# A change to a kernel

A Trainium2 kernel in raw Bass. Each change is traced through the code before it is run; then its result is given, and at the end why.

## The inputs

From the reference program:

~~~python
kernel_name = 'mk_lm_tower_d2_tok_ids256_r4_1a3ced'
~~~

The reference program's inputs, by name, type and shape:

~~~text
x: int32 [8, 512]
L0_tok_emb_byte: float32 [64, 64]
L0_tok_hash_tables: float32 [4, 1024, 64]
L0_tok_Wq: float32 [64, 64]
L0_tok_bq: float32 [64]
L0_tok_conv_w: float32 [64, 1, 4]
L0_tok_conv_b: float32 [64]
L0_tok_Win: float32 [132, 128]
L0_tok_b_in: float32 [128]
L0_tok_Wg: float32 [128, 32]
L0_tok_bg: float32 [32]
L0_tok_Wi: float32 [128, 32]
L0_tok_bi: float32 [32]
L0_tok_Wo: float32 [32, 128]
L0_tok_bo: float32 [128]
L0_tok_ln_g: float32 [128]
L0_tok_ln_b: float32 [128]
L0_tok_mlp_w: float32 [3, 128, 128]
L0_tok_mlp_b: float32 [3, 128]
L0_tok_Wout: float32 [128, 64]
L0_tok_bout: float32 [64]
L0_attn_Wq: float32 [64, 64]
L0_attn_bq: float32 [64]
L0_attn_Wk: float32 [64, 64]
L0_attn_bk: float32 [64]
L0_attn_Wv: float32 [64, 64]
L0_attn_bv: float32 [64]
L0_attn_Wo: float32 [64, 64]
L0_attn_bo: float32 [64]
L0_attn_shift_logits: float32 [4, 4]
L0_attn_alibi_slope: float32 [4]
L0_ffn_W1: float32 [64, 256]
L0_ffn_b1: float32 [256]
L0_ffn_Wg: float32 [256, 8]
L0_ffn_bg: float32 [8]
L0_ffn_Wd: float32 [8, 256, 64]
L0_ffn_bd: float32 [8, 64]
L1_attn_Wqkv: float32 [64, 1536]
L1_attn_bqkv: float32 [1536]
L1_attn_W0: float32 [512, 64]
L1_attn_b0: float32 [64]
L1_ffn_Wq_pk: float32 [64, 512]
L1_ffn_pk_keys: float32 [2, 64, 8, 32]
L1_ffn_Wq: float32 [64, 512]
L1_ffn_keys_table: float32 [32768, 64]
L1_ffn_values_table: float32 [32768, 64]
L1_ffn_Wo: float32 [512, 64]
~~~

## The kernel

This version passes the check below. Parts that the changes do not touch are left out, as marked.

~~~python
from contextlib import ExitStack
import concourse.bass as bass
from concourse import mybir
F32 = mybir.dt.float32
BF16 = mybir.dt.bfloat16
I32 = mybir.dt.int32
U32 = mybir.dt.uint32
ALU = mybir.AluOpType
ACT = mybir.ActivationFunctionType
AX = mybir.AxisListType
P = 128
D = 64
B, T = 8, 512
NTOK = B * T
TT = T // P
# ... lines 16 to 18 left out
        self.eng, self.sem, self.n = eng, sem, 0
    def did(self, ins):
        ins.then_inc(self.sem, 1)
        self.n += 1
        return self.n
    def wait(self, n=None):
        self.eng.wait_ge(self.sem, self.n if n is None else n)
# ... lines 26 to 29 left out
def held(eng, sem, value, passed):
    eng.wait_ge(sem, value)
    eng.sem_inc(passed, 1)
def bc(ap, axis, n):
    a = ap.unsqueeze(axis)
    shape = list(a.shape)
    shape[axis] = n
    return a.broadcast_to(shape)
# ... lines 38 to 48 left out
        ins = dve.tensor_scalar(xn[:, t, :], x[:, t, :], moments[:, t, 0:1], std[:, t:t + 1], ALU.subtract, ALU.mult)
# ... lines 50 to 58 left out
E_TOK, H_TOK, S_TOK, KC, NM, NR = 64, 128, 32, 4, 4, 3
VOCAB, BASE, HASH_MOD = 64, 257, 1024
WINDOWS, MATCH_OFFSETS = (2, 4, 8, 16), (1, 2, 4, 8)
NW, WMAX, CHUNK = len(WINDOWS), 16, 32
# ... lines 63 to 83 left out
        def sb(name, shape, dt=F32):
            return ctx.enter_context(nc.sbuf_tensor("tok_" + name, shape, dt))
# ... lines 86 to 88 left out
        def sem(name):
            sems.append(ctx.enter_context(nc.semaphore("tok_" + name)))
            return sems[-1]
# ... lines 92 to 116 left out
        ident = sb("ident", [P, P])
# ... lines 118 to 207 left out
        R = range(2)
        chars = sb("chars", [VOCAB, 2, T], I32)
        shifted = sb("shifted", [NM, 2, T], I32)
        own = sb("own", [NM, 2, T], I32)
        idx_now = sb("idx_now", [P, 2, TT * NW], I32)
        rows = [sb(f"rows{b}", [P, TT, NW, E_TOK]) for b in R]
# ... lines 214 to 248 left out
        S = {n: sem(n) for n in names.split()}
        dve_steps, pool_passed, pe_passed = sem("dve_steps"), sem("pool_passed"), sem("pe_passed")
# ... lines 251 to 462 left out
FB = 2 * T - P
# ... lines 464 to 467 left out
STACK = len(QPARTS) * DH0
def shifted_attention(nc, w, h_in, h_out):
    with ExitStack() as ctx:
        def sb(name, shape, dt=F32):
            return ctx.enter_context(nc.sbuf_tensor("at0_" + name, shape, dt))
# ... lines 473 to 475 left out
        def sem(name):
            sems.append(ctx.enter_context(nc.semaphore("at0_" + name)))
            return sems[-1]
# ... lines 479 to 484 left out
        wo = sb("wo", [D + 1, D])
# ... lines 486 to 491 left out
        ident = sb("ident", [P, P])
# ... lines 493 to 496 left out
        bias = sb("bias", [P, HEADS0, NSH, FB])
# ... lines 498 to 508 left out
        rest = [sb(f"rest{k}", [STACK, T]) for k in range(2)]
# ... lines 510 to 513 left out
        prob = [sb(f"prob{k}", [P, NSH, T]) for k in range(2)]
        psum_p = [sb(f"psum_p{k}", [P, NSH // 2, T]) for k in range(3)]
        probT = [sb(f"probT{k}", [P, TT, P]) for k in range(2)]
        rowmax = [sb(f"rowmax{k}", [P, NSH // 2]) for k in range(2)]
        negmax = [sb(f"negmax{k}", [P, 1]) for k in range(2)]
# ... lines 519 to 526 left out
        ps_c = ps("ps_c", [P, T])
        ps_v = ps("ps_v", [P, T])
# ... lines 529 to 532 left out
        S = {n: sem(n) for n in names.split()}
        dve_steps, gp_steps = sem("dve_steps"), sem("gp_steps")
        dve_passed, pe_passed, sp_passed = sem("dve_passed"), sem("pe_passed"), sem("sp_passed")
# ... lines 536 to 629 left out
        with nc.Block() as block:
# ... lines 631 to 646 left out
            def _(dve):
# ... lines 648 to 668 left out
                def stacks(k, b, m):
                    dst = kS[b][m // 2][:, PAD0:] if m % 2 else qS[b][m // 2][:, :]
# ... lines 671 to 726 left out
                    dve.sem_inc(S["y_ready"], 1)
# ... lines 728 to 809 left out
            def _(pe):
# ... lines 811 to 833 left out
                def body(i, b, more):
# ... lines 835 to 852 left out
                    def values(u):
                        h = u % HEADS0
                        pe.wait_ge(S["pT_ready"], UNITS * i + u + 1)
                        if u >= 2:
                            pe.wait_ge(S["context_part"], UNITS * i + u - 1)
                        for t in range(TT):
                            mm = pe.matmul([ps_c, ps_v][u % 2][:, u * DH0:(u + 1) * DH0], probT[u % 2][:, t, :], vsum[b][:, t, h * DH0:(h + 1) * DH0],
                                           start=(t == 0), stop=(t == TT - 1))
                        mm.then_inc(S["ctx_ps"], 1)
# ... lines 862 to 885 left out
HEADS1 = 8
PAIRS = HEADS1 // 2
ROWS3 = 3 * NTOK
BD_PARTS = 3
def experts_and_projection(nc, w, w1_, h_in, h_out, qkvT):
    with ExitStack() as ctx:
        def sb(name, shape, dt=F32):
            return ctx.enter_context(nc.sbuf_tensor("exp_" + name, shape, dt))
# ... lines 894 to 896 left out
        def sem(name):
            sems.append(ctx.enter_context(nc.semaphore("exp_" + name)))
            return sems[-1]
        R = range(2)
# ... lines 901 to 912 left out
        ident = sb("ident", [P, P])
# ... lines 914 to 921 left out
        prob = sb("prob", [P, TT, EXPERTS])
# ... lines 923 to 926 left out
        best = sb("best", [P, TT])
# ... lines 928 to 930 left out
        rows = [sb(f"rows{f}", [P, T, 3]) for f in range(PAIRS)]
# ... lines 932 to 934 left out
        ps_r = [ps(f"ps_r{k}") for k in range(3)]
# ... lines 936 to 939 left out
        S = {n: sem(n) for n in names.split()}
        dve_steps, dve_passed, pe_passed, sp_passed = sem("dve_steps"), sem("dve_passed"), sem("pe_passed"), sem("sp_passed")
# ... lines 942 to 1000 left out
        with nc.Block() as block:
# ... lines 1002 to 1005 left out
                sp.sem_inc(S["y_stored"], 32)
# ... lines 1007 to 1033 left out
            def _(dve):
# ... lines 1035 to 1045 left out
                def first():
                    dve.sem_clear(dve_steps)
                    moment(0, 0)
                    normalised(0, 0)
                    transposed(0, xnT[0])
                    s.restart()
# ... lines 1052 to 1058 stand in the diff
                    s.did(dve.tensor_reduce(pmax[:, :], g, AX.X, ALU.max))
                    s.wait()
                    dve.tensor_tensor(prob[:, :, :], g, bc(pmax[:, :], 2, EXPERTS), ALU.subtract).then_inc(S["T_used"], 1)
                    dve.wait_ge(S["gates_exp"], k + 1)
                    s.did(dve.tensor_reduce(psum_e[:, :], prob[:, :, :], AX.X, ALU.add))
# ... lines 1064 to 1108 left out
                        dve.sem_inc(S["y_ready"], 1)
# ... lines 1110 to 1200 left out
HEADS2, NKEYS, DKEY, TOPK = 8, 64, 32, 16
NKV = NKEYS * NKEYS
GROUPS = 2 * HEADS2
LOW = -3.0e38
# ... lines 1205 to 1213 left out
CANDS = sum((e - a) * n for a, e, n in RUNS)
KV = 2 * D
GSLOTS = 5
UN = TT * HEADS2
class Round:
    def __init__(self, c):
        self.c = c
        self.par = c % 2
        self.dia = c < B - 1
        self.mix = 0 <= c < B
        self.cau = c >= 1
    def at(self, each, offset):
        return each * self.c + offset
    def chosen(self, t):
        return 0 <= 4 * self.c + t + 2 < B * TT
    def compared(self, t):
        return 0 <= 4 * self.c + t + 3 < B * TT
    def front_uses(self, t):
        if self.c < 0:
            return t + 3 * max(0, t - 1)
        each = 3 if not self.dia else 4
        return self.at(16, 13 + each * t)
def rounds(eng, body):
    for c in range(-1, B + 1):
        body(Round(c))
# ... lines 1239 to 1252 stand in the diff
            return ctx.enter_context(nc.sbuf_tensor("sq_" + name, shape, dt))
        def ps(name):
            return ctx.enter_context(nc.psum_tensor("sq_" + name, [P, 512], F32))
        sems = []
        def sem(name):
# ... lines 1258 to 1272 stand in the diff
        stats = sb("stats", [P, 6])
        moments = sb("moments", [P, 2])
# ... lines 1275 to 1280 left out
        wq = sb("wq", [D, HEADS2 * D])
        head_base_i = sb("head_base_i", [P, HEADS2], I32)
        head_base = sb("head_base", [P, HEADS2])
        cand_id_i = sb("cand_id_i", [P, CANDS], I32)
# ... lines 1285 to 1296 stand in the diff
        is_cand = [sb(f"is_cand{k}", [P, TOPK, CANDS]) for k in R]
        row_f = sb("row_f", [P, HEADS2, TOPK])
        row = [sb(f"row{b}", [P, HEADS2, TOPK], I32) for b in range(3)]
        weight = [sb(f"weight{b}", [P, HEADS2, TOPK]) for b in range(3)]
        wsum = sb("wsum", [P, HEADS2])
        rows = [sb(f"rows{k}", [P, TOPK, KV]) for k in range(GSLOTS)]
        qT = [sb(f"qT{b}", [P, PAIRS, T]) for b in R]
        kv = [sb(f"kv{b}", [P, TT, 2, HEADS2, D]) for b in R]
        future = sb("future", [P, P])
        wo = sb("wo", [P, PAIRS, D])
        c_x = sb("c_x", [P, TT, D])
        kT = sb("kT", [P, PAIRS, T])
        c_negmax, c_sums, c_inv = (sb("c_" + n, [P, UN]) for n in ("negmax", "sums", "inv"))
        prob = [sb(f"prob{k}", [P, T]) for k in R]
        probT = [sb(f"probT{k}", [P, T]) for k in R]
        out = [sb(f"out{k}", [P, HEADS2, D]) for k in R]
        outT = sb("outT", [P, PAIRS, P])
        y = sb("y", [P, TT, D])
        ps_d = [ps(f"ps_d{k}") for k in R]
        ps_v = ps("ps_v")
        ps_f = ps("ps_f")
        ps_c = [ps(f"ps_c{k}") for k in R]
# ... lines 1319 to 1329 stand in the diff
            @block.sync
            def _(sp):
                for dst, src in ((wpkT, "Wq_pkT"), (keysT, "keysT")):
                    sp.dma_start(dst[:, :, :], w2[src]).then_inc(loaded, 16)
# ... lines 1334 to 1354 left out
            def _(pe):
                pe.wait_ge(loaded, 32)
                for g in range(GROUPS):
                    if g == 8:
                        pe.wait_ge(dve_made, 1)
                    mm = pe.matmul(ps_f[0:D, (g % 8) * NKEYS:(g % 8 + 1) * NKEYS], wpkT[:, g, :], keysT[:, g, :], start=True, stop=True)
                    if g % 8 == 7:
                        mm.then_inc(pe_made, 1)
            @block.vector
# ... lines 1364 to 1369 stand in the diff
                for half in R:
                    dve.wait_ge(pe_made, half + 1)
                    dve.tensor_copy(wsim[:, half * 512:(half + 1) * 512], ps_f[0:D, :]).then_inc(dve_made, 1)
# ... lines 1373 to 1390 stand in the diff
                            sp.wait_ge(mid_stored[t], r.at(16, 16))
# ... lines 1392 to 1402 stand in the diff
                sp.wait_ge(S["y_stored"], 16 * (B + 1))
            @block.gpsimd
            def _(pool):
                def body(r):
# ... lines 1407 to 1413 stand in the diff
                            pool.indirect_dma_start(rows[r.at(UN, j) % GSLOTS][:, k, :], None, w2["table"],
                                                    bass.IndirectOffsetOnAxis(row[(4 * r.c + t) % 3][:, h, k:k + 1], 0)).then_inc(gathered[r.at(UN, j) % GSLOTS], 16)
                rounds(pool, body)
            @block.tensor
            def _(pe):
                pe.sem_inc(S["d_exp"], 2)
                pe.sem_inc(S["d_vals_used"], 1)
                pe.sem_inc(S["f_used"], 1)
                pe.sem_inc(S["c_scores"], 1)
                pe.sem_inc(S["c_probs"], 2)
                pe.sem_inc(S["t_used"], 1)
                pe.sem_inc(S["o_used"], 1)
                pe.sem_inc(S["mix_used"], 1)
# ... lines 1427 to 1439 stand in the diff
                        f = slice((h % 2) * D, (h % 2 + 1) * D)
# ... lines 1441 to 1474 stand in the diff
                            pe.wait_ge(S["d_vals_used"], r.at(TT, TT + (u + 1) // HEADS2 + 1))
                        pe.wait_ge(S["rows_weighted"], r.at(UN, u + 1))
                        slot = rows[r.at(UN, u) % GSLOTS]
                        for g in range(TOPK // 4):
                            mm = pe.matmul(ps_v[:, :], ident[:, :], slot[:, 4 * g:4 * g + 4, :].rearrange("p k c -> p (k c)"), start=(g == 0), stop=(g == TOPK // 4 - 1))
                        mm.then_inc(S["mix_ps"], 1)
                    if r.cau:
                        pe.wait_ge(S["q_ready"], r.at(TT, 0))
                        held(pe, S["kv_ready"], r.at(1, 0), pe_passed)
                        for f in range(PAIRS):
                            pe.wait_ge(S["t_used"], t_at(f + 1))
                            for t in range(TT):
                                mm = pe.transpose(ps_t[:, t * P:(t + 1) * P], kv[1 - r.par][:, t, 0, 2 * f:2 * f + 2, :].rearrange("p h c -> p (h c)"), ident[:, :])
                            mm.then_inc(S["t_ps"], 1)
# ... lines 1489 to 1497 stand in the diff
                        if r.cau:
                            if j + 1 < UN:
# ... lines 1500 to 1506 stand in the diff
                            pe.wait_ge(S["f_used"], r.front_uses(t) + h - 1)
                            if h < 4:
                                mm = pe.matmul(ps_f[:, :], x, wsim[:, (h - 2) * 512:(h - 1) * 512], start=True, stop=True)
                            else:
# ... lines 1511 to 1516 stand in the diff
                            pe.wait_ge(S["d_vals_used"], r.at(TT, TT + t + 1))
# ... lines 1518 to 1529 stand in the diff
            def _(act):
                def body(r):
                    def t_at(n):
                        return r.at(TUSES, n - TUSES)
                    if r.cau:
# ... lines 1535 to 1546 stand in the diff
                                w_ = (t + 1) * P
                                act.wait_ge(S["c_max"], r.at(UN, j + 1 - UN))
                                act.activation(prob[j % 2][:, 0:w_], ps_c[j % 2][:, 0:w_], ACT.Exp, bias=c_negmax[:, j:j + 1],
                                               accum_out=c_sums[:, j:j + 1]).then_inc(S["c_probs"], 1)
                            if 1 <= j <= UN:
# ... lines 1552 to 1559 stand in the diff
                            n = tile % TT
                            act.wait_ge(S["f_ps"], r.front_uses(t) + h - 1)
                            if h < 4:
                                if h == 2:
                                    act.wait_ge(S["sim_used"], tile + 1)
                                ins = act.activation(sim[tile % 2][:, (h - 2) * HEADS2:(h - 1) * HEADS2, :], ps_f[:, :].rearrange("p (g k) -> p g k", k=NKEYS), ACT.Copy)
# ... lines 1566 to 1568 left out
                                    act.sem_inc(S["sim_ready"], 1)
                            else:
                                past(act, S["c_scores"], r.at(UN, 8 * t + 1 - UN))
                                half = tile // TT % 2
                                act.activation(qT[half][:, :, n * P:(n + 1) * P], ps_f[:, :].rearrange("p (f t) -> p f t", t=P), ACT.Copy,
                                               scale=float(D) ** -0.5).then_inc(S["f_used"], 1)
                                act.wait_ge(S["f_used"], r.front_uses(t) + 4)
                                act.sem_inc(S["q_ready"], 1)
                        if j < UN and h == 6 and r.chosen(t):
# ... lines 1578 to 1580 left out
                            act.activation(wt[:, :, :], wt[:, :, :], ACT.Exp).then_inc(S["weight_exp"], 1)
                        if j < UN and h == 7 and r.dia:
                            a = d_attn[:, t * HEADS1:(t + 1) * HEADS1]
                            act.wait_ge(S["d_pre"], r.at(TT, TT + t + 1))
                            act.activation(a, a, ACT.Exp).then_inc(S["d_attn"], 1)
                            act.wait_ge(S["moments_ready"], r.at(TT, TT + t + 1))
# ... lines 1587 to 1594 stand in the diff
                                act.wait_ge(S["weight_ready"], r.at(TT, t + 1))
                            n = r.at(UN, j)
                            act.wait_ge(gathered[n % GSLOTS], 16 * TOPK * (n // GSLOTS + 1))
                            slot = rows[n % GSLOTS]
                            for k in range(TOPK):
                                ins = act.activation(slot[:, k, :], slot[:, k, :], ACT.Copy, scale=weight[(4 * r.c + t) % 3][:, h, k:k + 1])
                            ins.then_inc(S["rows_weighted"], 1)
                rounds(act, body)
            @block.vector
            def _(dve):
# ... lines 1605 to 1627 stand in the diff
                    dve.wait_ge(S["d_vals"], r.at(TT, TT + t + 1))
                    dve.tensor_tensor(weighted[:, :, :], ps_v[:, :].rearrange("p (h o) -> p h o", o=D), bc(d_attn[:, units], 2, D), ALU.mult).then_inc(S["d_vals_used"], 1)
                    dve.wait_ge(S["d_vals_used"], r.at(TT, TT + t + 2))
# ... lines 1631 to 1641 stand in the diff
                    dve.wait_ge(S["moments_ready"], r.at(TT, TT + t + 1))
                    dve.wait_ge(S["std_ready"], r.at(TT, TT + t + 1))
                    s.did(dve.reciprocal(std[:, :], std[:, :]))
                    past(dve, S["f_ps"], r.front_uses(t))
                    s.wait()
# ... lines 1647 to 1700 stand in the diff
                            s.wait()
                            dve.sem_inc(S["sim_used"], 1)
                    elif piece in (4, 5):
                        next8(range(8 * (piece - 4), 8 * (piece - 3)), top, top_at, sim_rest)
# ... lines 1705 to 1713 stand in the diff
                    elif piece in (10, 11, 12, 13):
                        s.wait()
# ... lines 1716 to 1722 stand in the diff
                        s.did(dve.reciprocal(wsum[:, :], wsum[:, :]))
                        s.wait()
                        dve.tensor_tensor(weight[b][:, :, :], weight[b][:, :, :], bc(wsum[:, :], 2, TOPK), ALU.mult).then_inc(S["weight_ready"], 1)
                def store_mix(r, u):
                    t, h = divmod(u, HEADS2)
                    dve.wait_ge(S["mix_ps"], r.at(UN, u + 1))
                    dve.tensor_reduce(kv[r.par][:, t, :, h, :], ps_v[:, :].rearrange("p (k m c) -> p m c k", k=4, m=2), AX.X, ALU.add).then_inc(S["mix_used"], 1)
                    if u == UN - 1:
                        dve.wait_ge(S["mix_used"], r.at(UN, UN + 1))
                        dve.sem_inc(S["kv_ready"], 1)
                def causal_max(r, u):
# ... lines 1734 to 1759 stand in the diff
                        if j < UN and r.chosen(t) and 2 * h < 15:
# ... lines 1761 to 1773 stand in the diff
                    s.restart()
                rounds(dve, body)
# ... lines 1776 to 1782 left out
def build(nc, a, out):
    outs = [nc.dram_tensor(f"h{n}", (NTOK, D), F32, kind="Internal").ap() for n in range(4)] + [out]
    tok = {k[7:]: v for k, v in a.items() if k.startswith("L0_tok_")}
    xpad = nc.dram_tensor("chars_padded", (B, WMAX + T), I32, kind="Internal").ap()
# ... lines 1787 to 1790 left out
    qkvT = nc.dram_tensor("qkvT", (PAIRS, P, ROWS3), F32, kind="Internal").ap()
# ... lines 1792 to 1823 left out
~~~

## The check

Each version is built for the chip and then run in the instruction-level simulator with its race detector on. The run must end, and the outputs must be finite and agree with the reference within bounds. A version can fail by a data race, a semaphore race, a deadlock, NaN or inf, wrong values, a read of memory that it has not written, or a refusal by the build. The simulator fills memory that was never written with NaN and refuses most reads of bytes that still belong to an earlier tile. The race detector takes semaphore waits and drains, with what follows from them, as order. Queue order serves between TensorE's matmuls and transposes, except in the row-tile case below; on another engine it does not order a compute instruction's write after an earlier compute instruction's read, whatever the distance. It also counts as data races, when nothing orders them, two engines on one PSUM bank and 32-partition quadrant, reads included; two matmuls from different row tiles of one tiling mode into one bank and quadrant; and two Pool instructions in which different Q7 cores both read or both write the same 16 partitions, the cores being counted from each operand's start partition. A wait on an engine's compute instruction covers its earlier compute instructions. Most reads of SBUF or PSUM bytes last written under another tensor's name are refused, padding included.

## Change 1, to the kernel above

~~~diff
--- before.py
+++ after.py
@@ -1052,7 +1052,7 @@
                 def copy_rows(k, f):
                     dve.wait_ge(stored[f], 16 * k + 16)
                     dve.wait_ge(S["rows_ps"], 12 * k + 3 * f + 1)
-                    dve.tensor_copy(rows[f][:, :, 0], ps_r[0][:, :]).then_inc(S["rows_dve"], 1)
+                    dve.tensor_scalar(rows[f][:, :, 0], ps_r[0][:, :], float(D) ** -0.5, None, ALU.mult).then_inc(S["rows_dve"], 1)
                 def route(k):
                     dve.wait_ge(S["T_ps"], use_gates(k) + 1)
                     g = ps_T[:, 0:TT * EXPERTS].rearrange("p (t e) -> p t e", e=EXPERTS)
@@ -1239,14 +1239,18 @@
 def past(eng, sem, value):
     if not isinstance(value, int) or value > 0:
         eng.wait_ge(sem, value)
-def idx_probs(u):
-    return PAIRS + u + max(0, (u - 1) // HEADS2)
-def idx_outs(t):
-    return PAIRS + min(8 * t + 9, UN) + t
-TUSES = PAIRS + UN + TT
-OUSES = UN + TT
-def idx_values(u):
-    return u + u // HEADS2
+def transposed_uses():
+    at, n = {}, PAIRS
+    for j in range(UN + 4):
+        if 1 <= j <= UN:
+            at["prob", j - 1] = n
+            n += 1
+        if j >= 10 and j % HEADS2 == 2:
+            at["out", j // HEADS2 - 1] = n
+            at["y", j // HEADS2 - 1] = n + 1
+            n += 2
+    return at, n
+T_AT, TUSES = transposed_uses()
 def sequence_pipeline(nc, w1, w2, qkvT, h_in, h_mid, h_out):
     with ExitStack() as ctx:
         def sb(name, shape, dt=F32):
@@ -1258,15 +1262,17 @@
             sems.append(ctx.enter_context(nc.semaphore("sq_" + name)))
             return sems[-1]
         R = range(2)
-        SCALE = float(D) ** -0.5
         ident = sb("ident", [P, P])
         eps = sb("eps", [P, 1])
         w0 = sb("w0", [P, PAIRS, 2 * D])
         b0 = sb("b0", [P, D])
-        d_q, d_k, d_v = (sb("d_" + n, [P, PAIRS, T]) for n in "qkv")
-        d_x = sb("d_x", [P, TT, D])
-        d_negmax, d_bias, d_diag, d_sums, d_attn = (sb("d_" + n, [P, UN]) for n in ("negmax", "bias", "diag", "sums", "attn"))
-        diag_out = [sb(f"diag_out{k}", [P, P]) for k in R]
+        d_q = [sb(f"d_q{k}", [P, PAIRS, T]) for k in R]
+        d_k = [sb(f"d_k{k}", [P, PAIRS, P]) for k in R]
+        d_v = [sb(f"d_v{k}", [P, PAIRS, P]) for k in R]
+        d_x = [sb(f"d_x{k}", [P, TT, D]) for k in R]
+        d_negmax, d_sums, d_attn = (sb("d_" + n, [P, UN]) for n in ("negmax", "sums", "attn"))
+        d_prod = sb("d_prod", [P, PAIRS, P])
+        head_sum = sb("head_sum", [P, 2])
         exp_out = [sb(f"exp_out{k}", [P, T]) for k in R]
         weighted = sb("weighted", [P, HEADS1, D])
         mid = sb("mid", [P, TT, D])
@@ -1285,12 +1291,10 @@
         cand_id = sb("cand_id", [P, CANDS])
         sim = [sb(f"sim{b}", [P, GROUPS, NKEYS]) for b in R]
         sim_rest = sb("sim_rest", [P, GROUPS, NKEYS])
-        top = sb("top", [P, GROUPS, TOPK])
+        tops = sb("tops", [P, 2, 2, HEADS2, TOPK])
         top_at = sb("top_at", [P, GROUPS, TOPK], U32)
-        top_at_f = sb("top_at_f", [P, GROUPS, TOPK])
-        cand = sb("cand", [P, HEADS2, CANDS])
+        cands = sb("cands", [P, 2, HEADS2, CANDS])
         cand_rest = sb("cand_rest", [P, HEADS2, CANDS])
-        cand_row = sb("cand_row", [P, HEADS2, CANDS])
         best = sb("best", [P, HEADS2, TOPK])
         best_at = sb("best_at", [P, HEADS2, TOPK], U32)
         best_at_f = sb("best_at_f", [P, HEADS2, TOPK])
@@ -1319,11 +1323,12 @@
         ps_t = ps("ps_t")
         ps_o = ps("ps_o")
         loaded, gp_made, dve_made, pe_made, zeroed = sem("loaded"), sem("gp_made"), sem("dve_made"), sem("pe_made"), sem("zeroed")
-        names = ("d_in d_used d_scores d_bias d_exp d_pre d_attn d_vals d_vals_used mid_ready "
+        names = ("d_q_in d_scores d_bias d_exp d_prod_ready d_dots d_pre d_attn d_vals d_vals_used mid_ready "
                  "moments_ready std_ready xn_ready f_ps f_used sim_ready sim_used best_centred weight_exp row_ready "
-                 "mix_used weight_ready rows_weighted mix_ps q_ready kv_ready c_in c_used c_scores c_max c_probs t_ps t_used o_ps o_used y_ready y_stored")
+                 "mix_used weight_ready rows_weighted mix_ps q_ready kv_ready c_in c_used c_scores c_max c_probs t_ps t_used c_vals o_used y_ready y_stored")
         S = {n: sem(n) for n in names.split()}
         mid_stored = [sem(f"mid_stored{t}") for t in range(TT)]
+        d_kv_in = [sem(f"d_kv_in{k}") for k in R]
         dve_steps, sp_passed, dve_passed, pe_passed, pool_passed = (sem(n) for n in ("dve_steps", "sp_passed", "dve_passed", "pe_passed", "pool_passed"))
         gathered = [nc.alloc_semaphore(f"sq_gathered{k}") for k in range(GSLOTS)]
         with nc.Block() as block:
@@ -1364,6 +1369,9 @@
             def _(dve):
                 dve.memset(w0[:, :, :], 0.0).then_inc(zeroed, 1)
                 dve.memset(eps[:, :], EPS)
+                dve.memset(head_sum[:, :], 0.0)
+                dve.memset(head_sum[0:D, 0:1], 1.0).then_inc(zeroed, 1)
+                dve.memset(head_sum[D:P, 1:2], 1.0).then_inc(zeroed, 1)
                 dve.wait_ge(gp_made, 4)
                 dve.tensor_copy(head_base[:, :], head_base_i[:, :])
                 dve.tensor_copy(cand_id[:, :], cand_id_i[:, :])
@@ -1373,18 +1381,19 @@
         with nc.Block() as block:
             @block.sync
             def _(sp):
-                for name in ("d_used", "c_used"):
-                    sp.sem_inc(S[name], 1)
+                sp.sem_inc(S["c_used"], 1)
                 for t in range(TT):
                     sp.sem_inc(mid_stored[t], 16)
                 sp.sem_inc(S["y_stored"], 16)
+                def load_q(q):
+                    src = qkvT[:, :, q * T:(q + 1) * T].rearrange("f p t -> p f t")
+                    sp.dma_start(d_q[q % 2][:, :, :], src).then_inc(S["d_q_in"], 16)
+                    sp.dma_start(d_x[q % 2][:, :, :], h_in[q * T:(q + 1) * T, :].rearrange("(t p) d -> p t d", p=P)).then_inc(S["d_q_in"], 16)
+                def load_kv(n):
+                    for m, dst in ((1, d_k), (2, d_v)):
+                        src = qkvT[:, :, m * NTOK + n * P:m * NTOK + (n + 1) * P].rearrange("f p t -> p f t")
+                        sp.dma_start(dst[n % 2][:, :, :], src).then_inc(d_kv_in[n % 2], 16)
                 def body(r):
-                    if r.dia:
-                        sp.wait_ge(S["d_used"], r.at(1, 2))
-                        for m, dst in enumerate((d_q, d_k, d_v)):
-                            src = qkvT[:, :, bass.ds(r.at(T, T + m * NTOK), T)].rearrange("f p t -> p f t")
-                            sp.dma_start(dst[:, :, :], src).then_inc(S["d_in"], 16)
-                        sp.dma_start(d_x[:, :, :], h_in[bass.ds(r.at(T, T), T), :].rearrange("(t p) d -> p t d", p=P)).then_inc(S["d_in"], 16)
                     if r.cau:
                         held(sp, S["c_used"], r.at(1, 0), sp_passed)
                         for t in range(TT):
@@ -1392,11 +1401,20 @@
                         sp.dma_start(c_x[:, :, :], h_mid[bass.ds(r.at(T, -T), T), :].rearrange("(t p) d -> p t d", p=P)).then_inc(S["c_in"], 16)
                     if r.dia:
                         for t in range(TT):
-                            sp.wait_ge(S["mid_ready"], r.at(TT, TT + t + 1))
+                            n = r.at(TT, TT + t)
+                            if n + 2 < B * TT:
+                                sp.wait_ge(S["d_vals"], n + 1)
+                                load_kv(n + 2)
+                            sp.wait_ge(S["mid_ready"], n + 1)
                             sp.dma_start(h_mid[bass.ds(r.at(T, T + t * P), P), :], mid[:, t, :]).then_inc(mid_stored[t], 16)
+                            if t == 0 and n + TT < B * TT:
+                                load_q(n // TT + 1)
                     if r.cau:
                         sp.wait_ge(S["y_ready"], r.at(1, 0))
                         sp.dma_start(h_out[bass.ds(r.at(T, -T), T), :].rearrange("(t p) d -> p t d", p=P), y[:, :, :]).then_inc(S["y_stored"], 16)
+                load_q(0)
+                load_kv(0)
+                load_kv(1)
                 rounds(sp, body)
                 for t in range(TT):
                     sp.wait_ge(mid_stored[t], 16 * (B + 1))
@@ -1407,7 +1425,7 @@
                     for j in range(UN if r.mix else 0):
                         t, h = divmod(j, HEADS2)
                         if h == 0:
-                            held(pool, S["row_ready"], r.at(TT, t + 1), pool_passed)
+                            pool.wait_ge(S["row_ready"], r.at(TT, t + 1))
                         if r.at(UN, j) >= GSLOTS:
                             pool.wait_ge(S["mix_ps"], r.at(UN, j + 1) - GSLOTS)
                         for k in range(TOPK):
@@ -1427,13 +1445,16 @@
                 def body(r):
                     def t_at(n):
                         return r.at(TUSES, n - TUSES)
-                    def o_at(n):
-                        return r.at(OUSES, n - OUSES)
                     def diagonal_scores(u):
                         t, h = divmod(u, HEADS1)
+                        n = r.at(TT, TT + t)
                         f = slice((h % 2) * D, (h % 2 + 1) * D)
+                        if u == 0:
+                            pe.wait_ge(S["d_q_in"], 32 * (n // TT + 1))
+                        if h == 0:
+                            pe.wait_ge(d_kv_in[n % 2], 32 * (n // 2 + 1))
                         pe.wait_ge(S["d_exp"], r.at(UN, UN + u + 1))
-                        pe.matmul(ps_d[u % 2][:, :], d_k[f, h // 2, t * P:(t + 1) * P], d_q[f, h // 2, :],
+                        pe.matmul(ps_d[u % 2][:, :], d_k[n % 2][f, h // 2, :], d_q[n // TT % 2][f, h // 2, :],
                                   start=True, stop=True).then_inc(S["d_scores"], 1)
                     def causal_scores(u):
                         t, h = divmod(u, HEADS2)
@@ -1441,34 +1462,33 @@
                         pe.wait_ge(S["c_probs"], r.at(UN, u + 1 - UN))
                         q = qT[1 - r.par][f, h // 2, t * P:(t + 1) * P]
                         own = slice(t * P, (t + 1) * P)
-                        if t:
-                            pe.matmul(ps_c[u % 2][:, 0:t * P], q, kT[f, h // 2, 0:t * P], start=True, stop=True)
-                        pe.matmul(ps_c[u % 2][:, own], q, kT[f, h // 2, own], start=True, stop=False)
+                        pe.matmul(ps_c[u % 2][:, 0:(t + 1) * P], q, kT[f, h // 2, 0:(t + 1) * P], start=True, stop=False)
                         pe.matmul(ps_c[u % 2][:, own], ident[:, :], future[:, :], start=False, stop=True).then_inc(S["c_scores"], 1)
                     def causal_transposes(u):
                         pe.wait_ge(S["c_probs"], r.at(UN, u + 3 - UN))
-                        pe.wait_ge(S["t_used"], t_at(idx_probs(u) + 1))
+                        pe.wait_ge(S["t_used"], t_at(T_AT["prob", u] + 1))
                         for k in range(u // HEADS2 + 1):
                             mm = pe.transpose(ps_t[:, k * P:(k + 1) * P], prob[u % 2][:, k * P:(k + 1) * P], ident[:, :])
                         mm.then_inc(S["t_ps"], 1)
                     def causal_values(u):
                         t, h = divmod(u, HEADS2)
-                        pe.wait_ge(S["t_used"], t_at(idx_probs(u) + 2))
-                        pe.wait_ge(S["o_used"], o_at(idx_values(u) + 1))
+                        pe.wait_ge(S["t_used"], t_at(T_AT["prob", u] + 2))
+                        if h == 0:
+                            pe.wait_ge(S["o_used"], r.at(TT, t + 1 - TT))
                         for k in range(t + 1):
-                            mm = pe.matmul(ps_o[:, 0:D], probT[u % 2][:, k * P:(k + 1) * P], kv[1 - r.par][:, k, 1, h, :],
+                            mm = pe.matmul(ps_o[:, h * D:(h + 1) * D], probT[u % 2][:, k * P:(k + 1) * P], kv[1 - r.par][:, k, 1, h, :],
                                            start=(k == 0), stop=(k == t))
-                        mm.then_inc(S["o_ps"], 1)
+                        mm.then_inc(S["c_vals"], 1)
                     def causal_projection(t):
-                        pe.wait_ge(S["t_used"], t_at(idx_outs(t) + 1))
-                        pe.wait_ge(S["o_used"], o_at(idx_values(8 * t + 7) + 2))
+                        pe.wait_ge(S["t_used"], t_at(T_AT["out", t] + 1))
+                        pe.wait_ge(S["o_used"], r.at(TT, t + 2 - TT))
                         for f in range(PAIRS):
                             mm = pe.transpose(ps_t[:, f * P:(f + 1) * P], out[t % 2][:, 2 * f:2 * f + 2, :].rearrange("p h c -> p (h c)"), ident[:, :])
                         mm.then_inc(S["t_ps"], 1)
-                        pe.wait_ge(S["t_used"], t_at(idx_outs(t) + 2))
+                        pe.wait_ge(S["t_used"], t_at(T_AT["out", t] + 2))
                         for f in range(PAIRS):
-                            mm = pe.matmul(ps_o[:, 0:D], outT[:, f, :], wo[:, f, :], start=(f == 0), stop=(f == PAIRS - 1))
-                        mm.then_inc(S["o_ps"], 1)
+                            mm = pe.matmul(ps_t[:, 0:D], outT[:, f, :], wo[:, f, :], start=(f == 0), stop=(f == PAIRS - 1))
+                        mm.then_inc(S["t_ps"], 1)
                     def mix(u):
                         pe.wait_ge(S["mix_used"], r.at(UN, u + 1))
                         if r.dia:
@@ -1489,9 +1509,8 @@
                         pe.wait_ge(S["t_used"], t_at(PAIRS + 1))
                         causal_scores(0)
                     if r.dia:
-                        pe.wait_ge(S["d_in"], r.at(64, 128))
                         diagonal_scores(0)
-                    for j in range(UN + 2):
+                    for j in range(UN + 4):
                         t, h = divmod(j, 8)
                         if r.dia and j + 1 < UN:
                             diagonal_scores(j + 1)
@@ -1500,7 +1519,7 @@
                                 causal_scores(j + 1)
                             if 1 <= j <= UN:
                                 causal_transposes(j - 1)
-                            if j >= 2:
+                            if 2 <= j < UN + 2:
                                 causal_values(j - 2)
                         if j < UN and 2 <= h <= 4 and r.compared(t):
                             x = xnT[:, (t + 3) % TT, :]
@@ -1511,6 +1530,12 @@
                                 for f in range(PAIRS):
                                     mm = pe.matmul(ps_f[:, f * P:(f + 1) * P], wq[:, f * P:(f + 1) * P], x, start=True, stop=True)
                             mm.then_inc(S["f_ps"], 1)
+                        if j < UN and h == 6 and r.dia:
+                            pe.wait_ge(S["f_used"], r.front_uses(t) + (3 if r.compared(t) else 0) + 1)
+                            pe.wait_ge(S["d_prod_ready"], r.at(TT, TT + t + 1))
+                            for f in range(PAIRS):
+                                mm = pe.matmul(ps_f[:, 2 * f:2 * f + 2], d_prod[:, f, :], head_sum[:, :], start=True, stop=True)
+                            mm.then_inc(S["d_dots"], 1)
                         if r.mix and 1 <= j <= UN:
                             mix(j - 1)
                         if j < UN and h == 7 and r.dia:
@@ -1518,12 +1543,12 @@
                             if r.mix:
                                 pe.wait_ge(S["mix_used"], r.at(UN, j + 1))
                             for f in range(PAIRS):
-                                mm = pe.matmul(ps_v[:, f * P:(f + 1) * P], d_v[:, f, t * P:(t + 1) * P], w0[:, f, :], start=True, stop=True)
+                                mm = pe.matmul(ps_v[:, f * P:(f + 1) * P], d_v[(4 * r.c + t) % 2][:, f, :], w0[:, f, :], start=True, stop=True)
                             mm.then_inc(S["d_vals"], 1)
                             pe.wait_ge(S["f_used"], r.front_uses(t) + (3 if r.compared(t) else 0) + 1)
                             held(pe, S["xn_ready"], r.at(TT, TT + t + 1), pe_passed)
                             pe.transpose(ps_f[0:D, 0:P], xn[:, :], ident[:, :]).then_inc(S["f_ps"], 1)
-                        if r.cau and j >= 9 and h == 1:
+                        if r.cau and j >= 10 and h == 2:
                             causal_projection(t - 1)
                 rounds(pe, body)
             @block.scalar
@@ -1535,12 +1560,12 @@
                         for f in range(PAIRS):
                             act.wait_ge(S["t_ps"], t_at(f + 1))
                             act.activation(kT[:, f, :], ps_t[:, :], ACT.Copy).then_inc(S["t_used"], 1)
-                    for j in range(UN + 2):
+                    for j in range(UN + 4):
                         t, h = divmod(j, 8)
                         if r.dia and j < UN:
                             act.wait_ge(S["d_bias"], r.at(UN, UN + j + 1))
                             act.wait_ge(S["d_exp"], r.at(UN, UN + j + 1))
-                            act.activation(exp_out[j % 2][:, :], ps_d[j % 2][:, :], ACT.Exp, bias=d_bias[:, j:j + 1], scale=SCALE,
+                            act.activation(exp_out[j % 2][:, :], ps_d[j % 2][:, :], ACT.Exp, bias=d_negmax[:, j:j + 1],
                                            accum_out=d_sums[:, j:j + 1]).then_inc(S["d_exp"], 1)
                         if r.cau:
                             if j < UN:
@@ -1552,8 +1577,8 @@
                                 u = j - 1
                                 w_ = (u // HEADS2 + 1) * P
                                 if u >= 2:
-                                    act.wait_ge(S["o_ps"], r.at(OUSES, idx_values(u - 2) + 1 - OUSES))
-                                act.wait_ge(S["t_ps"], t_at(idx_probs(u) + 1))
+                                    act.wait_ge(S["c_vals"], r.at(UN, u - 1 - UN))
+                                act.wait_ge(S["t_ps"], t_at(T_AT["prob", u] + 1))
                                 act.activation(probT[u % 2][:, 0:w_], ps_t[:, 0:w_], ACT.Copy).then_inc(S["t_used"], 1)
                         if j < UN and 2 <= h <= 4 and r.compared(t):
                             tile = 4 * r.c + t + 3
@@ -1587,8 +1612,8 @@
                             act.activation(std[:, :], moments[:, 1:2], ACT.Sqrt, bias=eps[:, 0:1]).then_inc(S["std_ready"], 1)
                             act.wait_ge(S["f_ps"], r.front_uses(t) + (3 if r.compared(t) else 0) + 1)
                             act.activation(xnT[:, t, :], ps_f[0:D, 0:P], ACT.Copy).then_inc(S["f_used"], 1)
-                        if r.cau and j >= 9 and h == 1:
-                            act.wait_ge(S["t_ps"], t_at(idx_outs(t - 1) + 1))
+                        if r.cau and j >= 10 and h == 2:
+                            act.wait_ge(S["t_ps"], t_at(T_AT["out", t - 1] + 1))
                             act.activation(outT[:, :, :], ps_t[:, :].rearrange("p (f t) -> p f t", t=P), ACT.Copy).then_inc(S["t_used"], 1)
                         if r.mix and j < UN:
                             if h == 0:
@@ -1605,23 +1630,25 @@
                 s = Steps(dve, dve_steps)
                 dve.sem_inc(S["sim_used"], 2)
                 def diagonal_unit(r, u):
-                    t = u // HEADS1
+                    t, h = divmod(u, HEADS1)
+                    n = r.at(TT, TT + t)
                     dve.wait_ge(S["d_scores"], r.at(UN, UN + u + 1))
-                    s.did(dve.tensor_tensor(diag_out[u % 2][:, :], ps_d[u % 2][:, t * P:(t + 1) * P], ident[:, :], ALU.mult))
-                    s.did(dve.tensor_reduce(d_negmax[:, u:u + 1], ps_d[u % 2][:, :], AX.X, ALU.max, negate=True))
-                    s.wait()
-                    s.did(dve.tensor_reduce(d_diag[:, u:u + 1], diag_out[u % 2][:, :], AX.X, ALU.add))
-                    dve.tensor_scalar(d_bias[:, u:u + 1], d_negmax[:, u:u + 1], SCALE, None, ALU.mult).then_inc(S["d_bias"], 1)
-                    if u % HEADS1 == HEADS1 - 1:
+                    dve.tensor_reduce(d_negmax[:, u:u + 1], ps_d[u % 2][:, :], AX.X, ALU.max, negate=True).then_inc(S["d_bias"], 1)
+                    if h == 4:
+                        dve.wait_ge(S["d_q_in"], 32 * (n // TT + 1))
+                        dve.wait_ge(d_kv_in[n % 2], 32 * (n // 2 + 1))
+                        dve.tensor_tensor(d_prod[:, :, :], d_q[n // TT % 2][:, :, t * P:(t + 1) * P], d_k[n % 2][:, :, :], ALU.mult).then_inc(S["d_prod_ready"], 1)
+                    if h == HEADS1 - 1:
                         units = slice(u + 1 - HEADS1, u + 1)
-                        s.wait()
+                        dve.wait_ge(S["d_dots"], n + 1)
                         dve.wait_ge(S["d_bias"], r.at(UN, UN + u + 1))
-                        dve.scalar_tensor_tensor(d_attn[:, units], d_diag[:, units], SCALE, d_bias[:, units], ALU.mult, ALU.add).then_inc(S["d_pre"], 1)
+                        dve.tensor_tensor(d_attn[:, units], ps_f[:, 0:HEADS1], d_negmax[:, units], ALU.add).then_inc(S["d_pre"], 1)
                 def diagonal_tile(r, t):
                     units = slice(t * HEADS1, (t + 1) * HEADS1)
                     dve.wait_ge(S["d_attn"], r.at(TT, TT + t + 1))
                     s.did(dve.reciprocal(d_sums[:, units], d_sums[:, units]))
-                    s.did(dve.tensor_tensor(d_x[:, t, :], d_x[:, t, :], b0[:, :], ALU.add))
+                    x = d_x[r.at(1, 1) % 2][:, t, :]
+                    s.did(dve.tensor_tensor(x, x, b0[:, :], ALU.add))
                     s.wait()
                     s.did(dve.tensor_tensor(d_attn[:, units], d_attn[:, units], d_sums[:, units], ALU.mult))
                     s.wait()
@@ -1631,11 +1658,8 @@
                     dve.wait_ge(mid_stored[t], r.at(16, 32))
                     s.did(dve.tensor_reduce(mid[:, t, :], weighted[:, :, :].rearrange("p h o -> p o h"), AX.X, ALU.add))
                     s.wait()
-                    s.did(dve.tensor_tensor(mid[:, t, :], mid[:, t, :], d_x[:, t, :], ALU.add))
-                    s.wait()
-                    dve.sem_inc(S["mid_ready"], 1)
-                    if t == TT - 1:
-                        dve.sem_inc(S["d_used"], 1)
+                    dve.tensor_tensor(mid[:, t, :], mid[:, t, :], x, ALU.add).then_inc(S["mid_ready"], 1)
+                    dve.wait_ge(S["mid_ready"], r.at(TT, TT + t + 1))
                     s.did(dve.bn_stats(stats[:, :], mid[:, t, :]))
                     s.wait()
                     dve.bn_aggr(moments[:, :], stats[:, :]).then_inc(S["moments_ready"], 1)
@@ -1647,54 +1671,54 @@
                     dve.tensor_scalar(xn[:, :], mid[:, t, :], moments[:, 0:1], std[:, 0:1], ALU.subtract, ALU.mult).then_inc(S["xn_ready"], 1)
                 def best8(groups, values, at, source, rest):
                     for g in groups:
-                        ins = dve.max(values[:, g, 0:8], source[:, g, :])
+                        ins = dve.max(values(g)[:, 0:8], source[:, g, :])
                     s.did(ins)
                     s.wait()
                     for g in groups:
-                        dve.match_replace(rest[:, g, :], values[:, g, 0:8], source[:, g, :], LOW)
-                        ins = dve.max_index(at[:, g, 0:8], values[:, g, 0:8], source[:, g, :])
+                        dve.match_replace(rest[:, g, :], values(g)[:, 0:8], source[:, g, :], LOW)
+                        ins = dve.max_index(at[:, g, 0:8], values(g)[:, 0:8], source[:, g, :])
                     s.did(ins)
                 def next8(groups, values, at, rest):
                     s.wait()
                     for g in groups:
-                        ins = dve.max(values[:, g, 8:16], rest[:, g, :])
+                        ins = dve.max(values(g)[:, 8:16], rest[:, g, :])
                     s.did(ins)
                     s.wait()
                     for g in groups:
-                        ins = dve.max_index(at[:, g, 8:16], values[:, g, 8:16], rest[:, g, :])
+                        ins = dve.max_index(at[:, g, 8:16], values(g)[:, 8:16], rest[:, g, :])
                     s.did(ins)
+                def top(g):
+                    return tops[:, g // HEADS2, 0, g % HEADS2, :]
+                def best_of(h):
+                    return best[:, h, :]
                 def candidates():
                     s.wait()
-                    s.did(dve.tensor_copy(top_at_f[:, :, :], top_at[:, :, :]))
-                    s.wait()
-                    second = top_at_f[:, HEADS2:GROUPS, :]
-                    s.did(dve.tensor_scalar(second, second, float(NKEYS), None, ALU.mult))
-                    s.wait()
-                    s.did(dve.tensor_tensor(second, second, bc(head_base[:, :], 2, TOPK), ALU.add))
+                    dve.tensor_copy(tops[:, 0, 1, :, :], top_at[:, 0:HEADS2, :])
+                    s.did(dve.tensor_scalar(tops[:, 1, 1, :, :], top_at[:, HEADS2:GROUPS, :], float(NKEYS), None, ALU.mult))
                     s.wait()
                     at = 0
                     for a0, a1, nb in RUNS:
                         na = a1 - a0
-                        for src, dst in ((top, cand), (top_at_f, cand_row)):
-                            ins = dve.tensor_tensor(
-                                dst[:, :, at:at + na * nb].rearrange("p h (a b) -> p h a b", b=nb),
-                                bc(src[:, 0:HEADS2, a0:a1], 3, nb), bc(src[:, HEADS2:GROUPS, 0:nb], 2, na), ALU.add)
+                        first = tops[:, 0, :, :, a0:a1].rearrange("p v h a -> p (v h) a")
+                        second = tops[:, 1, :, :, 0:nb].rearrange("p v h b -> p (v h) b")
+                        ins = dve.tensor_tensor(
+                            cands[:, :, :, at:at + na * nb].rearrange("p v h (a b) -> p (v h) a b", b=nb),
+                            bc(first, 3, nb), bc(second, 2, na), ALU.add)
                         at += na * nb
                     s.did(ins)
-                    s.wait()
                 def table_rows(heads):
                     for h in heads:
                         eq = is_cand[h % 2][:, :, :]
                         s.did(dve.tensor_tensor(eq, bc(cand_id[:, :], 1, TOPK), bc(best_at_f[:, h, :], 2, CANDS), ALU.is_equal))
                         s.wait()
-                        s.did(dve.tensor_tensor(eq, eq, bc(cand_row[:, h, :], 1, TOPK), ALU.mult))
+                        s.did(dve.tensor_tensor(eq, eq, bc(cands[:, 1, h, :], 1, TOPK), ALU.mult))
                         s.wait()
                         s.did(dve.tensor_reduce(row_f[:, h, :], eq, AX.X, ALU.add))
                 def choose(r, t, piece):
                     tile = 4 * r.c + t + 2
                     b = tile % 3
                     if piece == 0:
-                        held(dve, S["sim_ready"], tile + 1, dve_passed)
+                        dve.wait_ge(S["sim_ready"], tile + 1)
                     if piece < 4:
                         best8(range(4 * piece, 4 * piece + 4), top, top_at, sim[tile % 2], sim_rest)
                         if piece == 3:
@@ -1705,9 +1729,9 @@
                     elif piece == 6:
                         candidates()
                     elif piece in (7, 8):
-                        best8(range(4 * (piece - 7), 4 * (piece - 6)), best, best_at, cand, cand_rest)
+                        best8(range(4 * (piece - 7), 4 * (piece - 6)), best_of, best_at, cands[:, 0], cand_rest)
                     elif piece == 9:
-                        next8(range(HEADS2), best, best_at, cand_rest)
+                        next8(range(HEADS2), best_of, best_at, cand_rest)
                         dve.tensor_tensor(weight[b][:, :, :], best[:, :, :], best[:, :, 0:1].broadcast_to([P, HEADS2, TOPK]), ALU.subtract).then_inc(S["best_centred"], 1)
                         s.wait()
                         s.did(dve.tensor_copy(best_at_f[:, :, :], best_at[:, :, :]))
@@ -1716,7 +1740,7 @@
                         table_rows(range(2 * (piece - 10), 2 * (piece - 9)))
                     elif piece == 14:
                         s.wait()
-                        dve.tensor_copy(row[b][:, :, :], row_f[:, :, :]).then_inc(S["row_ready"], 1)
+                        dve.tensor_tensor(row[b][:, :, :], row_f[:, :, :], bc(head_base[:, :], 2, TOPK), ALU.add).then_inc(S["row_ready"], 1)
                         dve.wait_ge(S["weight_exp"], tile + 1)
                         s.did(dve.tensor_reduce(wsum[:, :], weight[b][:, :, :], AX.X, ALU.add))
                         s.wait()
@@ -1734,26 +1758,24 @@
                     w_ = (u // HEADS2 + 1) * P
                     dve.wait_ge(S["c_scores"], r.at(UN, u + 2 - UN))
                     dve.tensor_reduce(c_negmax[:, u:u + 1], ps_c[u % 2][:, 0:w_], AX.X, ALU.max, negate=True).then_inc(S["c_max"], 1)
-                def causal_normalise(r, u):
-                    t, h = divmod(u, HEADS2)
-                    dve.wait_ge(S["o_ps"], r.at(OUSES, idx_values(u) + 1 - OUSES))
-                    s.did(dve.reciprocal(c_inv[:, u:u + 1], c_sums[:, u:u + 1]))
-                    s.wait()
-                    dve.tensor_scalar(out[t % 2][:, h, :], ps_o[:, 0:D], c_inv[:, u:u + 1], None, ALU.mult).then_inc(S["o_used"], 1)
+                def causal_normalise(r, t):
+                    units = slice(t * HEADS2, (t + 1) * HEADS2)
+                    dve.wait_ge(S["c_vals"], r.at(UN, (t + 1) * HEADS2 - UN))
+                    s.did(dve.reciprocal(c_inv[:, units], c_sums[:, units]))
+                    s.wait()
+                    dve.tensor_tensor(out[t % 2][:, :, :], ps_o[:, :].rearrange("p (h c) -> p h c", c=D), bc(c_inv[:, units], 2, D), ALU.mult).then_inc(S["o_used"], 1)
                 def causal_tile(r, t):
                     if t == 0:
                         dve.wait_ge(S["c_in"], r.at(16, 0))
                         dve.wait_ge(S["y_stored"], r.at(16, 0))
-                    dve.wait_ge(S["o_ps"], r.at(OUSES, idx_values(8 * t + 7) + 2 - OUSES))
-                    dve.tensor_tensor(y[:, t, :], ps_o[:, 0:D], c_x[:, t, :], ALU.add).then_inc(S["o_used"], 1)
+                    dve.wait_ge(S["t_ps"], r.at(TUSES, T_AT["y", t] + 1 - TUSES))
+                    dve.tensor_tensor(y[:, t, :], ps_t[:, 0:D], c_x[:, t, :], ALU.add).then_inc(S["t_used"], 1)
                     if t == TT - 1:
-                        dve.wait_ge(S["o_used"], r.at(OUSES, 1))
+                        dve.wait_ge(S["t_used"], r.at(TUSES, 1))
                         dve.sem_inc(S["y_ready"], 1)
                         dve.sem_inc(S["c_used"], 1)
                 def body(r):
-                    if r.dia:
-                        held(dve, S["d_in"], r.at(64, 128), dve_passed)
-                    for j in range(UN + 2):
+                    for j in range(UN + 4):
                         t, h = divmod(j, 8)
                         if r.dia and j < UN:
                             diagonal_unit(r, j)
@@ -1761,13 +1783,13 @@
                             choose(r, t, 2 * h)
                         if r.cau and j < UN:
                             causal_max(r, j)
-                        if r.cau and j >= 2:
-                            causal_normalise(r, j - 2)
                         if j < UN and r.chosen(t) and 2 * h + 1 < 14:
                             choose(r, t, 2 * h + 1)
                         if r.mix and 1 <= j <= UN:
                             store_mix(r, j - 1)
                         if r.cau and j >= 9 and h == 1:
+                            causal_normalise(r, t - 1)
+                        if r.cau and j >= 10 and h == 2:
                             causal_tile(r, t - 1)
                         if r.dia and j < UN and h == 7:
                             diagonal_tile(r, t)
~~~

### Trace

1. The diff in order.
 - `copy_rows`: `tensor_copy` from `ps_r[0]` becomes `tensor_scalar` times D^-0.5 into `rows[f][:, :, 0]`.
 - `transposed_uses`: new table `T_AT`, `TUSES` for bank `ps_t`. `OUSES` goes.
 - Buffers: `d_q`, `d_k`, `d_v`, `d_x` doubled. `d_prod`, `head_sum`, `tops`, `cands` are new. `diag_out`, `d_diag`, `d_bias`, `cand_row`, `top_at_f` go.
 - Semaphores: `d_q_in`, `d_kv_in[2]`, `d_prod_ready`, `d_dots`, `c_vals` are new. `d_used`, `o_ps` go.
 - Setup: three memsets touching `head_sum`.
 - SP: `load_q`, `load_kv` prefetch. Pool: `held` becomes a plain wait.
 - PE: merged causal scores, values into `ps_o[:, h*D:...]`, projection into `ps_t`, dots into `ps_f`, loops to UN + 4.
 - ACT: `SCALE` dropped, waits renumbered.
 - DVE: diagonal unit rewritten, `mid_ready` on its instruction, `best8`/`next8`/`candidates` rewritten with a final `s.wait()` removed, `head_base` added at the row store, normalise once per tile.

2. `copy_rows`: is the operand legal, and does it scale q? VectorE may read fp32 PSUM, and the output is SBUF. The tile is `[P, T, 3]` and only component 0 is scaled, while readers take column m * NTOK + token. Whether component 0 becomes exactly the m = 0 plane depends on the store, which is left out. This stays a secondary doubt about values.

3. Does the `ps_t` numbering match issue order? The four kT uses are 0..3. At j = 1, prob 0 is 4. At j = 10, prob 9 is 13, out 0 is 14 and y 0 is 15; at j = 11, prob 10 is 16. PE issues transposes of `j - 1`, then at h == 2 the projection: the same order. At j = 34, out 3 and y 3 take 42 and 43, so TUSES = 44. `t_used` starts at 1, and each use waits for its index + 1. ACT frees the out use and DVE the y use, separated by PE's wait on `T_AT["out", t] + 2`, so the mixed increments are serialized.

4. Is `ps_o` protected? Head groups run one after another in one bank, so a `start=True` clears only the bits of finished groups. At h == 0, `o_used` must reach 4c + t - 3. For t = 1, c = 1 that is 2: the initial 1 plus normalise(0). DVE runs normalise(0) at j = 9 after `c_vals` 8, which PE gives at j = 9 with values(7). PE's values(8) is at j = 10. No cycle and no overlap.

5. Diagonal prefetch. `load_kv(n + 2)` waits for `d_vals` n + 1, and PE reached that matmul after `d_prod_ready` n + 1, so DVE's read of `d_k[n % 2]` and PE's scores are done. The slot semaphore adds 32 per load: tiles 0, 2, 4 need 32, 64, 96. The next load starts only after both engines passed the wait for the present one. `load_q(q + 1)` follows `mid_ready` of tile 0 of batch q, which lies behind DVE's last `d_x` read and PE's last `d_q` read of batch q - 1. DVE's repeated `d_q_in` wait in tiles 1 to 3 is already satisfied. Last trip: n = 30, 31 skip `load_kv`, and n = 28 skips `load_q`. All closed.

6. Dots in `ps_f`. PE waits until every earlier front use is freed, then for `d_prod_ready`. The writer of `d_prod` at h == 4 follows DVE's earlier `d_dots` wait. DVE reads `ps_f[:, 0:8]` at h == 7 after `d_dots`. PE's next write there is the `xn` transpose behind `xn_ready`, a later DVE instruction whose completion covers the read. DVE's j = 7 waits for PE's j = 6, which needs DVE only up to j = 5 or so. No deadlock appears.

7. `head_sum` setup: `dve.memset(head_sum[:, :], 0.0)` is followed directly by `dve.memset(head_sum[0:D, 0:1], 1.0)`. The two writes overlap in column 0 with no wait between. Both are on VectorE; the check counts semaphore waits and drains as order. The Trainium skill (VectorE: DVE Perf Modes) states that the per-op DRAIN is not a data-visibility fence; its measurements concern reads after writes. This write after write is a suspicious place, not yet decisive.

8. Does each `choose` piece wait before reading what the previous one wrote? Piece 3 to 4: `next8` begins with `s.wait()`. Piece 5 to 6: `candidates` begins with `s.wait()`. Inside, `tops[:, 0, 1]` and `tops[:, 1, 1]` are written, `s.did`, `s.wait()`, then the RUNS loop reads them: the copy is covered by the later instruction's increment. The merged views keep one stride for (v h), so at most four dimensions arise.

9. Piece 6 to 7. `candidates` now ends `s.did(ins)`, with the old `s.wait()` gone. Piece 7 calls `best8(range(0, 4), best_of, best_at, cands[:, 0], cand_rest)`, whose first instruction is `dve.max(values(g)[:, 0:8], source[:, g, :])`, with no wait ahead. Does anything stand between? In `body`, piece 6 is issued at h == 3 by `choose(r, t, 2 * h)`, then `causal_max` if `r.cau`, then piece 7 by `choose(r, t, 2 * h + 1)`.

10. Run c = -1: `chosen(t)` needs -4 + t + 2 >= 0, so t = 2 first, at j = 19. `r.cau` is false, so the queue holds the last RUNS `tensor_tensor`, writing columns of `cands[:, :, :, at:...]` for heads 0 to 7, then at once `dve.max` over `cands[:, 0, 0, :]`, including those columns. `s.n` counts the write, but its semaphore is not waited for until after all four `max` instructions. In a later round `causal_max` waits on `c_scores`, a PE event that does not depend on the `cands` write, so it gives no order either. The Trainium skill (VectorE: DVE Perf Modes) states that a same-engine read after write needs a semaphore and was measured stale without one. This suspicion does not close: it is an unordered read after write on SBUF.

11. Remaining: `table_rows` reads `cands[:, 1, h, :]` after several `s.wait()` calls. `mid_ready` on the add instruction is awaited before `bn_stats`. `row[b]` writes keep their earlier protection. Merged `causal_scores` spans at most 512 fp32, one bank, and the mask accumulates on bits just set.

12. Weighing. The missing wait between the `cands` write and `dve.max` exists on every schedule and in every tile. The `head_sum` memsets may be reported even sooner, as the same class. The scaling doubt would show only in the final comparison. A data race report is the forecast.

Verdict before the run: it fails with a data race (chance of passing: 5 in 100).

### Result

The version failed with a data race.

~~~text
RaceCondition: Single-core race (core 0)
WRITE(sq_head_sum) without proper synchronization with prior op WRITE(sq_head_sum) which is DVE instruction #2019, but this WRITE is only synchronized with DVE instructions through #2016.
Prior Instruction I-7271 : DVE Memset out=[dt.float32@sq_head_sum_set:[[2, 128], [1, 2]]] mode=Const constant=0 
Current Instruction I-7272 : DVE Memset out=[dt.float32@sq_head_sum_set:[[2, 64], [1, 1]]] mode=Const constant=1065353216  update:S[sq_zeroed]++1
~~~

## Trying a fix

Step 7 found it: prior I-7271 is DVE #2019, the zero fill of `sq_head_sum`. Current I-7272, the ones in `[0:D, 0:1]`, is ordered only through #2016; the `[D:P, 1:2]` fill shares the slip. Disjoint zero quarters remove both overlaps. The same slip, steps 9 and 10, gets its `s.wait()`.

~~~diff
--- before.py
+++ after.py
@@ -1370,5 +1370,6 @@
                 dve.memset(w0[:, :, :], 0.0).then_inc(zeroed, 1)
                 dve.memset(eps[:, :], EPS)
-                dve.memset(head_sum[:, :], 0.0)
+                dve.memset(head_sum[0:D, 1:2], 0.0)
+                dve.memset(head_sum[D:P, 0:1], 0.0)
                 dve.memset(head_sum[0:D, 0:1], 1.0).then_inc(zeroed, 1)
                 dve.memset(head_sum[D:P, 1:2], 1.0).then_inc(zeroed, 1)
@@ -1707,4 +1708,5 @@
                         at += na * nb
                     s.did(ins)
+                    s.wait()
                 def table_rows(heads):
                     for h in heads:
~~~

The four memsets write disjoint quarters of `head_sum`, so no order among them is needed, and `zeroed` keeps its counts. The restored wait orders the `cands` writes before piece 7 and counts only an instruction already issued, so it cannot deadlock. The main risk is values: `rows[f]` is `[P, T, 3]`, and if its store, left out, keeps the three components interleaved, scaling component 0 does not scale the plane that `load_q` reads. Chance of passing: 62 in 100.

The patched version gave wrong values.

~~~text
output 0 (8, 512, 64): relative error 1.022e+00 (under 2e-2 is asked for); farthest at (0, 92, 10): -352.2193908691406 for 8.4564790725708
~~~

### A second try, on top of the first

The race reports are gone: the first patch holds, and a second fault of the same change now shows. `copy_rows` scales only `rows[f][:, :, 0]`, one of three components of every token. `load_q` takes columns 0 to NTOK - 1 of `qkvT`, which has ROWS3 = 3 * NTOK columns. The store is left out; likely it writes the `[P, T, 3]` tile as it stands, at column 3 * token + component. The q plane then holds all three components, two unscaled, and the k and v planes hold scaled columns. Meanwhile the exponential and `d_attn` dropped SCALE. Output 0 is 1.022e+00 off. The repair here scales exactly what is read as q, whatever the store's layout: copy unscaled, then scale `d_q` once per batch after its load and before any score.

~~~diff
--- before.py
+++ after.py
@@ -1053,5 +1053,5 @@
                     dve.wait_ge(stored[f], 16 * k + 16)
                     dve.wait_ge(S["rows_ps"], 12 * k + 3 * f + 1)
-                    dve.tensor_scalar(rows[f][:, :, 0], ps_r[0][:, :], float(D) ** -0.5, None, ALU.mult).then_inc(S["rows_dve"], 1)
+                    dve.tensor_copy(rows[f][:, :, 0], ps_r[0][:, :]).then_inc(S["rows_dve"], 1)
                 def route(k):
                     dve.wait_ge(S["T_ps"], use_gates(k) + 1)
@@ -1324,5 +1324,5 @@
         ps_o = ps("ps_o")
         loaded, gp_made, dve_made, pe_made, zeroed = sem("loaded"), sem("gp_made"), sem("dve_made"), sem("pe_made"), sem("zeroed")
-        names = ("d_q_in d_scores d_bias d_exp d_prod_ready d_dots d_pre d_attn d_vals d_vals_used mid_ready "
+        names = ("d_q_in d_q_scaled d_scores d_bias d_exp d_prod_ready d_dots d_pre d_attn d_vals d_vals_used mid_ready "
                  "moments_ready std_ready xn_ready f_ps f_used sim_ready sim_used best_centred weight_exp row_ready "
                  "mix_used weight_ready rows_weighted mix_ps q_ready kv_ready c_in c_used c_scores c_max c_probs t_ps t_used c_vals o_used y_ready y_stored")
@@ -1452,5 +1452,5 @@
                         f = slice((h % 2) * D, (h % 2 + 1) * D)
                         if u == 0:
-                            pe.wait_ge(S["d_q_in"], 32 * (n // TT + 1))
+                            pe.wait_ge(S["d_q_scaled"], n // TT + 1)
                         if h == 0:
                             pe.wait_ge(d_kv_in[n % 2], 32 * (n // 2 + 1))
@@ -1778,4 +1778,8 @@
                         dve.sem_inc(S["c_used"], 1)
                 def body(r):
+                    if r.dia:
+                        dve.wait_ge(S["d_q_in"], r.at(32, 64))
+                        q = d_q[r.at(1, 1) % 2]
+                        dve.tensor_scalar(q[:, :, :], q[:, :, :], float(D) ** -0.5, None, ALU.mult).then_inc(S["d_q_scaled"], 1)
                     for j in range(UN + 4):
                         t, h = divmod(j, 8)
~~~

Scores and dots both read the scaled `d_q`, so their bias and exponent agree with the dropped SCALE, and k and v are untouched. DVE waits for `d_q_in` 32(c + 2), PE for `d_q_scaled` c + 2; DVE's product at h == 4 follows scores that PE issued behind that wait. The next load into the slot lies behind `mid_ready`. Risks are one more semaphore and another value fault, both small. Chance of passing: 86 in 100.

The patched version passed the check.

The run confirms the second patch within the check; it was not run on a chip. It cures the fault: `d_q` is scaled once per batch, whatever the store's layout. It gives up the fold into `copy_rows`, and PE's first scores now wait for DVE. The interleaved store stays a guess at left-out lines. "The race reports are gone": only one was shown. No run tested the patch without the restored `s.wait()`, so no run shows that it is needed; that rests on the printed code.

## Why change 1 failed

Two rules decide the case. The first comes from the check: queue position on VectorE does not order overlapping writes; only semaphore waits and drains, with what follows from them, do. Before the change there was no `head_sum`, and `candidates` ended with a wait.

Whether a chip would be harmed is not settled. The Trainium skill (VectorE: DVE Perf Modes) reports stale same-engine reads after writes; the reported pair is a write after a write.

The second rule is arithmetic: a factor may move upstream only if it reaches all of the operand, and nothing else. Before the change `copy_rows` applied no factor, and D^-0.5 entered at the exponential, at `d_bias` and at the diagonal term. That protected the values whatever columns were loaded as q. The runs bear out that scaling q after its load gives right values, where scaling component 0 did not.

The trace in hindsight. The forecast of a data race was right, but it rested mainly on another race. Step 7 found the reported pair, yet called it "a suspicious place, not yet decisive". That is false: the two memsets of the reported pair overlap on 64 elements with no wait between them, which the check's stated rule already makes a race. Step 12 ranked it behind `cands`, although it conceded the memsets "may be reported even sooner".

Steps 9 and 10 hold on recount: first at c = -1, t = 2, j = 19. That race was never reported, because the simulator stopped before it, and the patched version has the wait again.

Step 2 raised the scaling doubt but left it "secondary". Step 12 was right that it would show only in the final comparison, and there it did. The patched version does not settle the store's layout, since its scaling does not depend on it.

To carry over. When a change fills a new VectorE buffer with a whole-tile memset and then overwrites parts of it, look for a wait or a drain between the overlapping writes, or check that the pieces are disjoint. Where a refactor drops a trailing `s.wait()`, check the first read or write of the same bytes after it. Where it moves a scale factor upstream, check that the scaled elements are exactly those that the reader takes as that operand.
